# A change to a kernel

A Trainium2 kernel in raw Bass. Each change is traced through the code before it is run; then its result is given, and at the end why.

## The inputs

From the reference program:

~~~python
kernel_name = 'mk_flamingo_gated_d4_seqx_r8_4c2d30'
~~~

The reference program's inputs, by name, type and shape:

~~~text
x: float32 [16, 56, 256]
ctx_512: float32 [16, 1500, 64]
g_xattn: float32 [4]
g_ffn: float32 [4]
L0_xattn_Wq: float32 [256, 256]
L0_xattn_Wkv_expand: float32 [512, 64]
L0_xattn_Wout: float32 [256, 256]
L0_ffn_router_weight: float32 [64, 256]
L0_ffn_router_bias: float32 [64]
L0_ffn_expert_bias: float32 [64, 256]
L1_xattn_Wq: float32 [2048, 256]
L1_xattn_w_kc_q: float32 [16, 128, 192]
L1_xattn_w_kc_kv: float32 [16, 128, 64]
L1_xattn_W_qr: float32 [16, 192, 64]
L1_xattn_W_kr: float32 [16, 64, 64]
L1_xattn_Wo: float32 [256, 2048]
L1_ffn_w_gate: float32 [1024, 256]
L1_ffn_w_up: float32 [1024, 256]
L1_ffn_w_down: float32 [256, 1024]
L2_xattn_Wq: float32 [2048, 256]
L2_xattn_w_kc_q: float32 [16, 128, 192]
L2_xattn_w_kc_kv: float32 [16, 128, 64]
L2_xattn_W_qr: float32 [16, 192, 64]
L2_xattn_W_kr: float32 [16, 64, 64]
L2_xattn_Wo: float32 [256, 2048]
L2_ffn_SU_ug: float32 [256]
L2_ffn_SU_dp: float32 [1024]
L2_ffn_Wscale_ug: float32 [2048]
L2_ffn_Wscale_dp: float32 [256]
L2_ffn_W_up: float32 [1024, 256]
L2_ffn_W_gate: float32 [1024, 256]
L2_ffn_W_down: float32 [256, 1024]
L3_xattn_Wq: float32 [256, 256]
L3_xattn_Wkv_expand: float32 [512, 64]
L3_xattn_Wout: float32 [256, 256]
L3_ffn_router_w: float32 [8, 256]
L3_ffn_w_gate_up: float32 [8, 256, 1024]
L3_ffn_w_down: float32 [8, 512, 256]
L3_ffn_shared_gate_up: float32 [256, 1024]
L3_ffn_shared_down: float32 [512, 256]
~~~

## The kernel

This version passes the check below. Parts that the changes do not touch are left out, as marked.

~~~python
from contextlib import ExitStack
import numpy as np
import concourse.bass as bass
from concourse import mybir
F32 = mybir.dt.float32
F32R = mybir.dt.float32r
BF16 = mybir.dt.bfloat16
ACT = mybir.ActivationFunctionType
ALU = mybir.AluOpType
X = mybir.AxisListType.X
B, S, C = 16, 56, 256
T = B * S
TP = 2 * S
NT = T // TP
HALF = T // 2
CC = C // 128
LK, DC = 1500, 64
NH = 16
HP = NH // 2
HD = C // NH
SK = 64
KT, KP = 12, 125
# ... lines 23 to 28 stand in the diff
ROUND = 12582912.0
def constants():
    def tables(length, dim):
        inv = (1.0 / 10000.0 ** (np.arange(0, dim, 2, dtype=np.float32) / np.float32(dim))).astype(np.float32)
        f = np.arange(length, dtype=np.float32)[:, None] * inv[None, :]
        return np.repeat(np.cos(f), 2, -1).astype(np.float32), np.repeat(np.sin(f), 2, -1).astype(np.float32)
    def hadamard(n):
        h = np.ones((1, 1), np.float32)
        while h.shape[0] < n:
            h = np.block([[h, h], [h, -h]])
        return np.ascontiguousarray(h, np.float32)
    c = {"ident": np.eye(128, dtype=np.float32), "had256": hadamard(256), "had128": hadamard(128)}
    cos, sin = tables(LK, DC)
    signed = np.concatenate([-sin[:, :DC // 2], sin[:, DC // 2:]], 1)
    c["rope_k"] = np.stack([cos, signed]).reshape(2, KP, KT * DC)
    cos, sin = tables(S, DQ)
    i = np.arange(QT * 128) % DQ
    turned = np.where(i < DQ // 2, 1, -1).astype(np.float32) * sin[:, (i + DQ // 2) % DQ]
    c["rope_q"] = np.ascontiguousarray(
        np.stack([cos[:, i], turned])[:, :, :3 * 128].reshape(2, S, 3, 128).transpose(3, 0, 2, 1)).astype(np.float32)
    q, k = np.arange(128)[:, None] % 64, np.arange(SK)[None, :]
# ... lines 50 to 55 stand in the diff
    def __init__(self, eng, sem):
        self.eng, self.sem, self.n = eng, sem, 0
    def __call__(self, ins):
        self.n += 1
        ins.then_inc(self.sem, 1)
        self.eng.wait_ge(self.sem, self.n)
class Alloc:
    def __init__(self, nc, ctx, stage):
        self.nc, self.ctx, self.stage = nc, ctx, stage
    def sb(self, name, shape, dt=F32):
        return self.ctx.enter_context(self.nc.sbuf_tensor(f"{self.stage}_{name}", shape, dt))
    def ps(self, name, shape, dt=F32):
        return self.ctx.enter_context(self.nc.psum_tensor(f"{self.stage}_{name}", shape, dt))
    def sem(self, name):
        s = self.nc.alloc_semaphore(f"{self.stage}_{name}")
        USED.append(s)
        return s
# ... lines 73 to 77 left out
class Norm:
    def __init__(self, nc, a, g, turned=None):
# ... lines 80 to 85 left out
        self.turned = turned or a.ps("ln_turned", [128, 2, 512])
# ... lines 87 to 93 left out
    def vector(self, dve):
# ... lines 95 to 103 left out
        dve.scalar_tensor_tensor(out=self.shift[:, :], in0=self.mv[:, :, 0], scalar=-1.0,
                                 in1=self.rstd[:, :], op0=ALU.mult, op1=ALU.mult).then_inc(self.scale_ready, 1)
        dve.wait_ge(self.scale_ready, 2)
        for t in range(NT):
            dve.tensor_scalar(g.xn[:, t, :], g.x[:, t, :], self.rstd[:, t:t + 1], self.shift[:, t:t + 1],
                              ALU.mult, ALU.add).then_inc(self.xn_ready, 1)
    def scalar(self, act):
# ... lines 111 to 113 left out
        for t in range(NT):
            act.wait_ge(self.turned_ready, t + 1)
            act.copy(g.xnT[:, :, t * TP:(t + 1) * TP],
                     self.turned[:, t % 2, 0:2 * TP].rearrange("p (c n) -> p c n", c=CC)).then_inc(self.xnT_ready, 1)
# ... lines 118 to 127 left out
def begin(nc, g, d):
    with ExitStack() as ctx:
        a = Alloc(nc, ctx, "begin")
        came = a.sem("came")
        set_ = a.sem("set")
        done = a.sem("done")
        raw = a.sb("gates_raw", [128, 8])
        with nc.Block() as block:
            @block.sync
            def _(sp):
                sp.dma_start(g.x[:, :, :], d["x"].rearrange("(t p) c -> p t c", p=TP)).then_inc(came, 16)
                sp.dma_start(g.ident[:, :], d["ident"]).then_inc(came, 16)
                sp.dma_start(raw[:, 0:4], d["g_xattn"].partition_broadcast(128)).then_inc(came, 16)
                sp.dma_start(raw[:, 4:8], d["g_ffn"].partition_broadcast(128)).then_inc(came, 16)
            @block.vector
            def _(dve):
                dve.memset(g.eps[:, :], EPS).then_inc(set_, 1)
            @block.scalar
            def _(act):
                act.wait_ge(came, 64)
                act.activation(g.gates[:, :], raw[:, :], ACT.Tanh).then_inc(done, 1)
def finish(nc, g, out):
    with ExitStack() as ctx:
        a = Alloc(nc, ctx, "finish")
        stored = a.sem("stored")
        with nc.Block() as block:
            @block.sync
# ... lines 155 to 161 stand in the diff
        a = Alloc(nc, ctx, f"xattn{layer}")
        wq = a.sb("wq", [128, CC, C])
        wkv = a.sb("wkv", [DC, 2 * C])
        wo = a.sb("wo", [128, CC, C])
        ctxT = a.sb("ctxT", [DC, B, 2, SK])
        causal = a.sb("causal", [128, SK])
        headmask = a.sb("headmask", [128, 8])
        kT = a.sb("kT", [128, CC, B, SK])
        values = a.sb("values", [128, B, HP, 2, HD])
        qT = a.sb("qT", [128, CC, T + 8])
        keys = a.sb("keys", [128, 4, 8, SK])
        sc = a.sb("scores", [128, 2, NH, SK])
# ... lines 174 to 176 left out
        oT = a.sb("outT", [128, CC, T])
# ... lines 178 to 181 left out
        norm = Norm(nc, a, g)
        ps_a = a.ps("ps_a", [128, 2, 512])
        ps_t = a.ps("ps_t", [128, 2, 512])
        ps_o = a.ps("ps_o", [128, 512])
        ps_y = a.ps("ps_y", [128, 512])
        came = a.sem("came")
# ... lines 188 to 196 left out
        turned = a.sem("turned")
        wT_ready = a.sem("wT_ready")
        o_done = a.sem("o_done")
        o_taken = a.sem("o_taken")
        y_done = a.sem("y_done")
        x_done = a.sem("x_done")
        chain = a.sem("dve_chain")
        KV, VV, QQ = 4, 16, 4
        with nc.Block() as block:
            @block.sync
            def _(sp):
                sp.dma_start(wkv[:, :], d[f"L{layer}_kv"]).then_inc(came, 16)
                sp.dma_start(ctxT[:, :, :, :], d["ctx_first"].rearrange("d (b e k) -> d b e k", b=B, e=2)).then_inc(came, 16)
                sp.dma_start(wq[:, :, :], d[f"L{layer}_wq"].rearrange("(c p) n -> p c n", p=128)).then_inc(came, 16)
                sp.dma_start(wo[:, :, :], d[f"L{layer}_wo"].rearrange("(c p) n -> p c n", p=128)).then_inc(came, 16)
                sp.dma_start(causal[:, :], d["causal"]).then_inc(came, 16)
# ... lines 213 to 218 stand in the diff
                pool.memset(qT[:, :, T:T + 8], 0.0).then_inc(zeroed, 1)
                pool.wait_ge(came, 96)
                pool.wait_ge(taken, KV)
                for n in range(2 * B):
                    b, c = n // 2, n % 2
                    if n >= 4:
                        pool.wait_ge(scores_done, (n - 4) // 4 + 1)
                    pool.tensor_tensor(keys[:, n % 4, :, :],
                                       kT[:, c, b, :].unsqueeze(1).to_broadcast([128, 8, SK]),
                                       headmask[:, :].unsqueeze(2).to_broadcast([128, 8, SK]),
                                       ALU.mult).then_inc(keys_ready, 1)
            @block.tensor
            def _(pe):
# ... lines 232 to 246 left out
                pe.wait_ge(norm.xnT_ready, NT)
# ... lines 248 to 267 left out
                def output(p):
                    pe.wait_ge(weights_ready, p + 1)
                    for j in range(HP):
# ... lines 271 to 274 left out
                        if j % 4 == 3:
                            last.then_inc(turned, 1)
# ... lines 277 to 285 left out
                    last.then_inc(o_done, 1)
                def project(p):
                    pe.wait_ge(o_taken, p + 1)
                    if p >= 1:
                        pe.wait_ge(x_done, p)
# ... lines 291 to 293 left out
                    last.then_inc(y_done, 1)
# ... lines 295 to 302 left out
            def _(act):
# ... lines 304 to 311 left out
                for b in range(B):
# ... lines 313 to 315 left out
                    act.copy(values[64:128, b, :, 1, :], v[64:128, :, 1, :]).then_inc(taken, 1)
                    n += 1
                norm.scalar(act)
                for m in range(CC):
                    for h in range(2):
                        act.wait_ge(prod, n + 1)
                        act.mul(qT[:, m, h * HALF:(h + 1) * HALF], ps_a[:, n % 2, 0:HALF], HD ** -0.5).then_inc(taken, 1)
# ... lines 323 to 326 left out
                def take(p):
                    for h in range(2):
                        act.wait_ge(turned, 2 * p + h + 1)
                        if p >= 2 and h == 0:
                            act.wait_ge(o_done, p - 1)
                        act.copy(wT[:, p % 2, 4 * h:4 * h + 4, :],
                                 ps_t[:, h, :].rearrange("p (j n) -> p j n", j=4)).then_inc(wT_ready, 1)
                    act.wait_ge(o_done, p + 1)
# ... lines 335 to 342 left out
            def _(dve):
                norm.vector(dve)
                step = Chain(dve, chain)
                if magnitudes is not None:
                    dve.wait_ge(lanes_came, 16)
                    dve.tensor_reduce(magnitudes, lanes[:, :], X, ALU.add, apply_absolute_value=True).then_inc(lanes_summed, 1)
                def soft(p):
                    u = p % 2
                    dve.wait_ge(scores_done, p + 1)
                    if p >= 2:
                        dve.wait_ge(turned, 2 * p - 2)
# ... lines 354 to 369 left out
                def add(p):
# ... lines 371 to 380 left out
def top8_ffn(nc, g, d):
    E = 64
    gate = g.gates[0:TP, 4:5]
    with ExitStack() as ctx:
        a = Alloc(nc, ctx, "ffn0")
        rw = a.sb("rw", [128, CC, E])
# ... lines 387 to 393 left out
        top = a.sb("top", [TP, NT])
        wT = a.sb("wT", [E, NT, TP])
        y = a.sb("y", [TP, NT, C])
        norm = Norm(nc, a, g)
        ps_l = a.ps("ps_l", [128, 512])
        ps_t = a.ps("ps_t", [128, 2, 512])
        ps_y = a.ps("ps_y", [128, 2, 512])
        came = a.sem("came")
# ... lines 402 to 405 left out
        turned = a.sem("turned")
        wT_ready = a.sem("wT_ready")
        y_done = a.sem("y_done")
        y_taken = a.sem("y_taken")
        chain = a.sem("dve_chain")
        with nc.Block() as block:
            @block.sync
            def _(sp):
                sp.dma_start(rw[:, :, :], d["L0_rw"].rearrange("(c p) n -> p c n", p=128)).then_inc(came, 16)
                sp.dma_start(bias[:, :], d["L0_rb"].partition_broadcast(TP)).then_inc(came, 16)
                sp.dma_start(eb[:, :], d["L0_eb"]).then_inc(came, 16)
# ... lines 417 to 436 left out
            def _(act):
                norm.scalar(act)
                act.wait_ge(shifted, 1)
                act.activation(e[:, :, :], e[:, :, :], ACT.Exp).then_inc(exp_done, 1)
                for t in range(NT):
                    act.wait_ge(turned, t + 1)
                    act.copy(wT[:, t, :], ps_t[0:E, t % 2, 0:TP]).then_inc(wT_ready, 1)
            @block.vector
            def _(dve):
                norm.vector(dve)
                step = Chain(dve, chain)
                wide = lambda v: v.unsqueeze(2).to_broadcast([TP, NT, E])
# ... lines 449 to 472 left out
def wait_from(eng, sem, value):
    if not (isinstance(value, int) and value <= 0):
        eng.wait_ge(sem, value)
def latent_outputs(a):
    return dict(ps=a.ps("ps_fold", [128, 2, 512]), folded=a.sem("folded"), taken=a.sem("folded_taken"))
# ... lines 478 to 489 left out
def queries_plain(nc, g, d, q, fold):
    IC = DQ // 2
    with ExitStack() as ctx:
# ... lines 493 to 502 left out
        norm = Norm(nc, a, g)
# ... lines 504 to 507 left out
        came, came_o = a.sem("came"), a.sem("came_o")
        z_done, z_ready, y_done, y_ready, a_done, a_ready, q_done, q_taken = (
# ... lines 510 to 512 left out
            def _(sp):
                sp.dma_start(wqrT[:, :, :], d["L1_wqrT"].rearrange("r (h i) -> r h i", h=NH)).then_inc(came, 16)
                sp.dma_start(wkrT[:, :, :], d["L1_wkrT"].rearrange("r (h e) -> r h e", h=NH)).then_inc(came, 16)
                sp.dma_start(wcqT[:, :, :, :], d["L1_wcqT"].rearrange("i (u h k) -> i u h k", u=2, h=NH)).then_inc(came, 16)
                sp.dma_start(wq[:, :, :], d["L1_wq"].rearrange("k (h n) -> k h n", h=NH)).then_inc(came, 16)
                sp.dma_start(wkv[:, :, :], d["L1_wkv"].rearrange("k (h n) -> k h n", h=NH)).then_inc(came_o, 16)
                sp.dma_start(wo[:, :, :], d["L1_wo"].rearrange("k (h n) -> k h n", h=NH)).then_inc(came_o, 16)
# ... lines 520 to 579 left out
            def _(dve):
                norm.vector(dve)
def queries_roped(nc, g, d, q, fold):
    with ExitStack() as ctx:
# ... lines 584 to 594 left out
        norm = Norm(nc, a, g)
        f = latent_outputs(a)
        ps_g = a.ps("ps_g", [128, 2, 512])
        ps_q = a.ps("ps_q", [128, 2, 512])
        came, came_o = a.sem("came"), a.sem("came_o")
        zeroed, z_done, z_ready, g_done, g_ready, u_done, u_ready, q_done, q_taken, u_used = (
            a.sem(n) for n in ("zeroed", "z_done", "z_ready", "g_done", "g_ready", "u_done", "u_ready", "q_done", "q_taken", "u_used"))
        with nc.Block() as block:
            @block.sync
            def _(sp):
                sp.dma_start(wqrT[:, :, :, :], d["L2_wqrT"].rearrange("r (v h i) -> r v h i", v=2, h=NH)).then_inc(came, 16)
                sp.dma_start(wkrT[:, :, :], d["L2_wkrT"].rearrange("r (h e) -> r h e", h=NH)).then_inc(came, 16)
                sp.dma_start(wcq[:, :, :], d["L2_wcq"].rearrange("k (h i) -> k h i", h=NH)).then_inc(came, 16)
                sp.dma_start(wq[:, :, :], d["L2_wq"].rearrange("k (h n) -> k h n", h=NH)).then_inc(came, 16)
                sp.dma_start(rope[:, :, :, :], d["rope_q"]).then_inc(came, 16)
                sp.dma_start(wkv[:, :, :], d["L2_wkv"].rearrange("k (h n) -> k h n", h=NH)).then_inc(came_o, 16)
                sp.dma_start(wo[:, :, :], d["L2_wo"].rearrange("k (h n) -> k h n", h=NH)).then_inc(came_o, 16)
            @block.gpsimd
            def _(pool):
                pool.memset(z[:, :, :, :, :, :], 0.0).then_inc(zeroed, 1)
            @block.tensor
            def _(pe):
# ... lines 617 to 638 left out
                def wide(n):
                    j, h, t = n // 6, n // 3 % 2, n % 3
                    if n >= 2:
                        pe.wait_ge(u_ready, 2 * n - 2)
                    for c in range(CC):
                        at = (3 * j + t) * 128
                        last = pe.matmul(ps_g[:, n % 2, 0:HALF], G[:, c, at:at + 128], g.xnT[:, c, h * HALF:(h + 1) * HALF],
                                         start=(c == 0), stop=(c == CC - 1))
                    last.then_inc(u_done, 1)
# ... lines 648 to 693 left out
def latent_attention(nc, g, d, layer, q):
# ... lines 695 to 698 left out
    with ExitStack() as ctx:
# ... lines 700 to 703 left out
        rows = [a.sb(f"rows{u}", [KP, KT, DC]) for u in range(2)]
# ... lines 705 to 732 left out
        with nc.Block() as block:
            @block.sync
            def _(sp):
                ctx_rows = d["ctx"].rearrange("b (p n) -> p b n", p=KP)
                def load(b, u):
                    wait_from(sp, roped, b - 1)
                    sp.dma_start(raw[u][:, :, :].rearrange("p t e -> p (t e)"),
                                 ctx_rows[:, bass.ds(b, 1), :].rearrange("p b n -> p (b n)")).then_inc(raw_came[u], 16)
                sp.dma_start(rope[:, :, :, :], d["rope_k"].rearrange("v p (t e) -> p v t e", t=KT)).then_inc(tables, 16)
                each_batch(sp, load)
# ... lines 743 to 762 left out
            def _(pe):
# ... lines 764 to 806 left out
                def batch(b, u):
                    ahead = not (isinstance(b, int) and b == B - 1)
# ... lines 809 to 827 left out
            def _(act):
# ... lines 829 to 853 left out
                def batch(b, u):
                    ahead = not (isinstance(b, int) and b == B - 1)
# ... lines 856 to 874 left out
            def _(dve):
# ... lines 876 to 914 left out
                def batch(b, u):
                    first = isinstance(b, int) and b == 0
                    ahead = not (isinstance(b, int) and b == B - 1)
# ... lines 918 to 941 left out
def latent_output(nc, g, layer, q, fold):
    gate = g.gates[0:TP, layer:layer + 1]
    with ExitStack() as ctx:
        a = Alloc(nc, ctx, f"out{layer}")
        ps = a.ps("ps", [128, 2, 512])
        y_done, x_done = a.sem("y_done"), a.sem("x_done")
        with nc.Block() as block:
            @block.tensor
            def _(pe):
                for t in range(NT):
                    if t >= 2:
                        pe.wait_ge(x_done, t - 1)
                    for j in range(HP):
                        last = pe.matmul(ps[0:TP, t % 2, 0:C], q[:, j, t * TP:(t + 1) * TP], fold[:, j, :],
                                         start=(j == 0), stop=(j == HP - 1))
                    last.then_inc(y_done, 1)
            @block.vector
            def _(dve):
                for t in range(NT):
                    dve.wait_ge(y_done, t + 1)
                    dve.scalar_tensor_tensor(out=g.x[:, t, :], in0=ps[0:TP, t % 2, 0:C], scalar=gate, in1=g.x[:, t, :],
                                             op0=ALU.mult, op1=ALU.add).then_inc(x_done, 1)
# ... lines 964 to 980 left out
def ternary_ffn(nc, g, d):
    gate = g.gates[0:TP, 5:6]
    NF = FF // 128
    with ExitStack() as ctx:
# ... lines 985 to 1004 left out
        hT = a.sb("hT", [128, NF, TP])
# ... lines 1006 to 1008 left out
        ps_t = a.ps("ps_t", [128, 2, 512])
        ps_y = a.ps("ps_y", [128, 2, 512])
        norm = Norm(nc, a, g, ps_t)
        came, came_w = a.sem("came"), a.sem("came_w")
# ... lines 1013 to 1017 left out
        with nc.Block() as block:
            @block.sync
            def _(sp):
                sp.dma_start(wf[:, 0, :].rearrange("p (c n) -> p c n", c=CC), d["L1_gate"].rearrange("(c p) n -> p c n", p=128)).then_inc(came_w, 16)
                sp.dma_start(wf[:, 1, :].rearrange("p (c n) -> p c n", c=CC), d["L1_up"].rearrange("(c p) n -> p c n", p=128)).then_inc(came_w, 16)
                sp.dma_start(wf[:, 2, :].rearrange("p (c n) -> p c n", c=NF), d["L1_down"].rearrange("(c p) n -> p c n", p=128)).then_inc(came_w, 16)
                sp.dma_start(had256[:, :, :], d["had256"].rearrange("(c p) n -> p c n", p=128)).then_inc(came, 16)
                sp.dma_start(had128[:, :], d["had128"]).then_inc(came, 16)
                sp.dma_start(part[:, :], d["lanes"]).then_inc(came, 16)
            @block.gpsimd
            def _(pool):
                pool.memset(onesm[:, :], 1.0).then_inc(ready, 1)
                pool.tensor_copy(identb[:, :], g.ident[:, :]).then_inc(ready, 1)
            @block.tensor
            def _(pe):
# ... lines 1033 to 1054 left out
                def inner(t):
# ... lines 1056 to 1079 left out
                def down(t):
# ... lines 1081 to 1124 left out
            def _(dve):
# ... lines 1126 to 1165 left out
                def quantise(t):
# ... lines 1167 to 1171 left out
                    wide = xh[:, 0:4, :].rearrange("p a n -> p (a n)")
# ... lines 1173 to 1176 left out
                    dve.tensor_scalar(yq[:, :], wide, -ROUND, None, ALU.add).then_inc(yq_ready, 1)
                def add(t):
                    dve.wait_ge(o_done, t + 1)
                    dve.scalar_tensor_tensor(out=g.x[:, t, :], in0=ps_y[0:TP, 0, 0:C], scalar=s2[:, t:t + 1], in1=g.x[:, t, :],
                                             op0=ALU.mult, op1=ALU.add).then_inc(x_done, 1)
# ... lines 1182 to 1190 left out
def hadamard_ffn(nc, g, d):
    gate = g.gates[0:TP, 6:7]
    NF = FF // 128
    with ExitStack() as ctx:
# ... lines 1195 to 1207 left out
        hT = a.sb("hT", [128, NF, T])
        ps_u = a.ps("ps_u", [128, 2, 512])
        ps_g = a.ps("ps_g", [128, 2, 512])
        ps_d = a.ps("ps_d", [128, 2, 512])
        norm = Norm(nc, a, g)
        came = a.sem("came")
        (had_ready, wd_ready, fold_done, fold_ready, xr_done, xr_ready, u_done, g_done, s_ready, h_ready, y_done, x_done,
         pool_chain, chain) = (a.sem(n) for n in ("had_ready", "wd_ready", "fold_done", "fold_ready", "xr_done", "xr_ready",
                                                  "u_done", "g_done", "s_ready", "h_ready", "y_done", "x_done", "pool_chain", "dve_chain"))
        with nc.Block() as block:
            @block.sync
            def _(sp):
                chunks = lambda v: v.rearrange("(c p) n -> p c n", p=128)
                for dst, src in ((wd[:, :, :], chunks(d["L2_down"])), (had128[:, :], d["had128"]), (had256[:, :, :], chunks(d["had256"])),
                                 (su_ug[:, :], d["L2_su_ug"]), (su_dp[:, :], d["L2_su_dp"]), (sc_ug[:, :], d["L2_sc_ug"]),
                                 (sc_dp[:, :], d["L2_sc_dp"].partition_broadcast(128)),
                                 (wu[:, :, :], chunks(d["L2_up"])), (wg[:, :, :], chunks(d["L2_gate"]))):
                    sp.dma_start(dst, src).then_inc(came, 16)
            @block.gpsimd
            def _(pool):
                pool.wait_ge(came, 144)
                got = butterflies(pool, Chain(pool, pool_chain), wd[:, :, :], wd2[:, :, :])
                pool.memset(s[:, :, :], 0.0).then_inc(wd_ready, 1)
            @block.tensor
            def _(pe):
                pe.wait_ge(wd_ready, 1)
                for k in range(NF):
                    if k >= 2:
                        pe.wait_ge(fold_ready, k - 1)
                    pe.matmul(ps_d[:, k % 2, 0:C], had128[:, :], wd2[:, k, :], start=True, stop=True).then_inc(fold_done, 1)
                norm.tensor(pe)
                pe.wait_ge(norm.xnT_ready, NT)
# ... lines 1240 to 1249 left out
                for n in range(2 * NF):
                    m, h = n // 2, n % 2
                    if n >= 2:
                        pe.wait_ge(h_ready, n - 1)
                    for w, ps, done in ((wg, ps_g, g_done), (wu, ps_u, u_done)):
# ... lines 1255 to 1257 left out
                        last.then_inc(done, 1)
                pe.wait_ge(fold_ready, NF)
                pe.wait_ge(h_ready, 2 * NF)
                for t in range(NT):
                    if t >= 2:
                        pe.wait_ge(x_done, t - 1)
# ... lines 1264 to 1266 left out
                    last.then_inc(y_done, 1)
            @block.scalar
            def _(act):
                norm.scalar(act)
                for n in range(4):
                    m, h = n // 2, n % 2
                    act.wait_ge(xr_done, n + 1)
                    act.copy(xr[:, m, h * HALF:(h + 1) * HALF], ps_u[:, n % 2, 0:HALF]).then_inc(xr_ready, 1)
                act.wait_ge(had_ready, CC + 2)
                for n in range(2 * NF):
                    act.wait_ge(g_done, n + 1)
                    if n >= 2:
                        act.wait_ge(h_ready, n - 1)
                    act.activation(s[:, n % 2, :], ps_g[:, n % 2, 0:HALF], ACT.Silu, scale=sc_ug[:, NF + n // 2:NF + n // 2 + 1]).then_inc(s_ready, 1)
            @block.vector
            def _(dve):
                step = Chain(dve, chain)
                dve.wait_ge(came, 144)
                for c in range(CC):
                    dve.tensor_scalar(had256[:, c, :], had256[:, c, :], su_ug[:, c:c + 1], None, ALU.mult).then_inc(had_ready, 1)
                step(dve.tensor_scalar(sc_ug[:, :], sc_ug[:, :], 1.0 / 16.0, None, ALU.mult))
                dve.tensor_tensor(sc_ug[:, 0:NF], sc_ug[:, 0:NF], su_dp[:, :], ALU.mult).then_inc(had_ready, 1)
                dve.tensor_scalar(sc_dp[:, :], sc_dp[:, :], 1.0 / 32.0, None, ALU.mult).then_inc(had_ready, 1)
                dve.wait_ge(had_ready, CC + 2)
                for k in range(NF):
                    dve.wait_ge(fold_done, k + 1)
                    dve.tensor_tensor(wd[:, k, :], ps_d[:, k % 2, 0:C], sc_dp[:, :], ALU.mult).then_inc(fold_ready, 1)
                norm.vector(dve)
                dve.wait_ge(wd_ready, 1)
                for n in range(2 * NF):
                    m, h = n // 2, n % 2
                    dve.wait_ge(s_ready, n + 1)
                    dve.wait_ge(u_done, n + 1)
                    dve.scalar_tensor_tensor(out=hT[:, m, h * HALF:(h + 1) * HALF], in0=ps_u[:, n % 2, 0:HALF], scalar=sc_ug[:, m:m + 1],
                                             in1=s[:, n % 2, :], op0=ALU.mult, op1=ALU.mult).then_inc(h_ready, 1)
                for t in range(NT):
# ... lines 1303 to 1441 stand in the diff
        g.xnT = a.sb("xnT", [128, CC, T])
        g.ident = a.sb("ident", [128, 128])
        g.gates = a.sb("gates", [128, 8])
        g.eps = a.sb("eps", [128, 1])
        g.magnitudes = a.sb("magnitudes", [48, 1])
        begin(nc, g, d)
        stages = [lambda: causal_attention(nc, g, d, 0, g.magnitudes[:, :]), lambda: top8_ffn(nc, g, d),
# ... lines 1449 to 1459 stand in the diff
def layouts(i):
    f = lambda v: np.ascontiguousarray(v)
    r = {"x": f(i["x"].reshape(T, C)), "g_xattn": f(i["g_xattn"].reshape(1, 4)), "g_ffn": f(i["g_ffn"].reshape(1, 4))}
    first = i["ctx_512"][:, :SK].transpose(2, 0, 1)
    r["ctx_first"] = f(np.stack([first, first], 2).reshape(DC, B * 2 * SK))
    for n in (0, 3):
        r[f"L{n}_wq"] = f(i[f"L{n}_xattn_Wq"].T)
        r[f"L{n}_kv"] = f(i[f"L{n}_xattn_Wkv_expand"].T)
        r[f"L{n}_wo"] = f(i[f"L{n}_xattn_Wout"].T)
    r["L0_rw"] = f(i["L0_ffn_router_weight"].T)
    r["L0_rb"] = f(i["L0_ffn_router_bias"].reshape(1, 64))
    r["L0_eb"] = f(i["L0_ffn_expert_bias"])
    r["ctx"] = f(i["ctx_512"].reshape(B, LK * DC))
    for n in (1, 2):
        w = {k: i[f"L{n}_xattn_{k}"] for k in ("Wq", "w_kc_q", "w_kc_kv", "W_qr", "W_kr", "Wo")}
        r[f"L{n}_wq"] = f(w["Wq"].reshape(NH, HK, C).transpose(1, 0, 2).reshape(HK, NH * C))
# ... lines 1476 to 1482 left out
        else:
            half = DQ // 2
            turned = np.concatenate([wqrT[:, :, half:], wqrT[:, :, :half]], 2)
# ... lines 1486 to 1509 left out
~~~

## The check

Each version is built for the chip and then run in the instruction-level simulator with its race detector on. The run must end, and the outputs must be finite and agree with the reference within bounds. A version can fail by a data race, a semaphore race, a deadlock, NaN or inf, wrong values, a read of memory that it has not written, or a refusal by the build. The simulator fills memory that was never written with NaN and refuses most reads of bytes that still belong to an earlier tile.

## Change 1, to the kernel above

~~~diff
--- before.py
+++ after.py
@@ -23,6 +23,8 @@
 DQ = 192
 QT = NH * DQ // 128
 HK = 128
+NE, F3 = 8, 512
+SLOT_TILES = (T - NE) // 128 + NE
 FF = 1024
 EPS = 1e-5
 MASKED = -3.0e38
@@ -50,6 +52,8 @@
     c["causal"] = np.where(k <= q, 0.0, MASKED).astype(np.float32)
     c["headmask"] = (np.arange(128)[:, None] // HD == np.arange(8)[None, :]).astype(np.float32)
     c["lanes"] = (np.arange(48)[:, None] // 16 == np.arange(3)[None, :]).astype(np.float32)
+    c["before"] = (np.arange(TP)[:, None] < np.arange(TP)[None, :]).astype(np.float32)
+    c["numbers"] = np.arange(SLOT_TILES, dtype=np.float32).reshape(1, SLOT_TILES)
     c["later"] = np.tile(np.arange(8, dtype=np.float32), (128, 1))
     return c
 class Chain:
@@ -155,7 +159,7 @@
             def _(sp):
                 sp.dma_start(out.rearrange("(t p) c -> p t c", p=TP), g.x[:, :, :]).then_inc(stored, 16)
                 sp.wait_ge(stored, 16)
-def causal_attention(nc, g, d, layer, magnitudes=None):
+def causal_attention(nc, g, d, layer, magnitudes=None, ahead=None):
     gate = g.gates[0:TP, layer:layer + 1]
     NP = B // 2
     with ExitStack() as ctx:
@@ -213,6 +217,8 @@
                 sp.dma_start(headmask[:, :], d["headmask"]).then_inc(came, 16)
                 if magnitudes is not None:
                     sp.dma_start(lanes[:, :], d["L1_lanes"]).then_inc(lanes_came, 16)
+                if ahead is not None:
+                    ahead(sp)
             @block.gpsimd
             def _(pool):
                 pool.memset(values[:, :, :, :, :], 0.0).then_inc(zeroed, 1)
@@ -1303,139 +1309,293 @@
                     dve.wait_ge(y_done, t + 1)
                     dve.scalar_tensor_tensor(out=g.x[:, t, :], in0=ps_d[0:TP, t % 2, 0:C], scalar=gate, in1=g.x[:, t, :],
                                              op0=ALU.mult, op1=ALU.add).then_inc(x_done, 1)
+def experts_weights(nc, g):
+    a = Alloc(nc, g.ctx, "experts")
+    g.wgu = a.sb("wgu", [128, NE, CC, 2 * F3])
+    g.wgu_came = a.sem("wgu_came")
+def load_experts(g, d, sp):
+    for e in range(NE):
+        sp.dma_start(g.wgu[:, e, :, :], d["L3_gu"][e].rearrange("(c p) n -> p c n", p=128)).then_inc(g.wgu_came, 16)
 def experts_ffn(nc, g, d):
-    NE, F4 = 8, 4
+    F4 = F3 // 128
+    gate = g.gates[0:TP, 7:8]
     with ExitStack() as ctx:
         a = Alloc(nc, ctx, "ffn3")
         rw = a.sb("rw", [128, CC, NE])
         later = a.sb("later", [128, NE])
+        before = a.sb("before", [TP, TP])
+        numbers = a.sb("numbers", [1, SLOT_TILES])
+        ones = a.sb("ones", [TP, TP])
         lg = a.sb("lg", [TP, NT, NE])
-        eq = a.sb("eq", [TP, NT, NE])
+        own = a.sb("own", [TP, NT, NE])
         top = a.sb("top", [TP, NT])
         first = a.sb("first", [TP, NT])
-        coef = a.sb("coef", [TP, NT, NE])
+        cum = a.sb("cum", [TP, NT + 1, NE])
+        tiles = a.sb("tiles", [TP, NE])
+        ends = a.sb("ends", [TP, NE])
+        base = a.sb("base", [TP, NE])
+        slot = a.sb("slot", [TP, NT], mybir.dt.int32)
+        passed = a.sb("passed", [1, SLOT_TILES, NE])
+        of_tile = a.sb("of_tile", [1, SLOT_TILES])
+        of_tile_i = a.sb("of_tile_i", [1, SLOT_TILES], mybir.dt.int32)
         sg = a.sb("sg", [TP, NT])
-        xsT = a.sb("xsT", [128, CC, T])
-        wgu = a.sb("wgu", [128, 2, CC, FF])
-        wdn = a.sb("wdn", [128, 2, F4, C])
-        s = a.sb("s", [128, 2, HALF])
+        wdn = a.sb("wdn", [128, NE, F4, C])
+        wsgu = a.sb("wsgu", [128, CC, 2 * F3])
+        wsdn = a.sb("wsdn", [128, F4, C])
+        s = a.sb("s", [128, 2, 512])
         hT = a.sb("hT", [128, F4, T])
-        ps_l = a.ps("ps_l", [128, 512])
+        rows = a.sb("rows", [128, SLOT_TILES, C])
+        xT = a.sb("xT", [128, 2, CC, 128])
+        inner = a.sb("inner", [128, 2, F3])
+        innerT = a.sb("innerT", [128, 2, F4, 128])
+        norm = Norm(nc, a, g)
+        ps_d = a.ps("ps_d", [128, 2, 512])
         ps_u = a.ps("ps_u", [128, 2, 512])
         ps_g = a.ps("ps_g", [128, 2, 512])
-        ps_d = a.ps("ps_d", [128, 512])
-        norm = Norm(nc, a, g)
-        came = a.sem("came")
-        w_came = [a.sem(f"w_came{u}") for u in range(2)]
-        (l_done, top_ready, sg_ready, xs_ready, xs_turned, xsT_ready, g_done, u_done, s_ready, h_ready, y_done, x_done, chain) = (
-            a.sem(n) for n in ("l_done", "top_ready", "sg_ready", "xs_ready", "xs_turned", "xsT_ready", "g_done", "u_done",
-                               "s_ready", "h_ready", "y_done", "x_done", "dve_chain"))
-        NN = NE + 1
+        ps_t = norm.turned
+        (came, shared_came, wdn_came, cleared, zero_stored, l_done, top_ready, sg_ready, xs_ready, own_ready, places_done,
+         slots_ready, scattered, first_came, rest_came, g_done, u_done, s_ready, h_ready, turned, xT_ready, gate_done, up_done,
+         silu_done, inner_ready, inner_turned, innerT_ready, down_done, y_ready, y_stored, o_done, x_done, chain) = (
+            a.sem(n) for n in ("came", "shared_came", "wdn_came", "cleared", "zero_stored", "l_done", "top_ready", "sg_ready",
+                               "xs_ready", "own_ready", "places_done", "slots_ready", "scattered", "first_came", "rest_came",
+                               "g_done", "u_done", "s_ready", "h_ready", "turned", "xT_ready", "gate_done", "up_done", "silu_done",
+                               "inner_ready", "inner_turned", "innerT_ready", "down_done", "y_ready", "y_stored", "o_done", "x_done", "dve_chain"))
+        gathered = [a.sem(f"gathered{t}") for t in range(NT)]
+        sorted_x = nc.dram_tensor("sorted_x", (SLOT_TILES * 128, C), F32).ap()
+        sorted_y = nc.dram_tensor("sorted_y", (SLOT_TILES * 128, C), F32).ap()
+        tiled = lambda v: v.rearrange("(j p) c -> p j c", p=128)
+        UNITS = 2 * F4
         with nc.Block() as block:
             @block.sync
             def _(sp):
                 sp.dma_start(rw[:, :, :], d["L3_rw"].rearrange("(c p) n -> p c n", p=128)).then_inc(came, 16)
                 sp.dma_start(later[:, :], d["later"]).then_inc(came, 16)
-                for e in range(NN):
-                    if e >= 2:
-                        sp.wait_ge(y_done, (e - 1) * NT)
-                    gu = d["L3_gu"][e] if e < NE else d["L3_sgu"]
-                    dn = d["L3_dn"][e] if e < NE else d["L3_sdn"]
-                    sp.dma_start(wgu[:, e % 2, :, :], gu.rearrange("(c p) n -> p c n", p=128)).then_inc(w_came[e % 2], 16)
-                    sp.dma_start(wdn[:, e % 2, :, :], dn.rearrange("(c p) n -> p c n", p=128)).then_inc(w_came[e % 2], 16)
+                sp.dma_start(before[:, :], d["before"]).then_inc(came, 16)
+                sp.dma_start(numbers[:, :], d["numbers"]).then_inc(came, 16)
+                sp.dma_start(wsgu[:, :, :], d["L3_sgu"].rearrange("(c p) n -> p c n", p=128)).then_inc(shared_came, 16)
+                sp.dma_start(wsdn[:, :, :], d["L3_sdn"].rearrange("(c p) n -> p c n", p=128)).then_inc(shared_came, 16)
+                sp.wait_ge(cleared, 1)
+                sp.dma_start(tiled(sorted_x), rows[:, :, :]).then_inc(zero_stored, 16)
+                for e in range(NE):
+                    sp.dma_start(wdn[:, e, :, :], d["L3_dn"][e].rearrange("(c p) n -> p c n", p=128)).then_inc(wdn_came, 16)
+                sp.wait_ge(scattered, 16 * NT)
+                sp.dma_start(rows[:, 0:2, :], tiled(sorted_x)[:, 0:2, :]).then_inc(first_came, 16)
+                sp.dma_start(rows[:, 2:, :], tiled(sorted_x)[:, 2:, :]).then_inc(rest_came, 16)
+                for j in range(SLOT_TILES):
+                    sp.wait_ge(y_ready, j + 1)
+                    sp.dma_start(tiled(sorted_y)[:, j, :], rows[:, j, :]).then_inc(y_stored, 16)
+            @block.gpsimd
+            def _(pool):
+                pool.memset(ones[:, :], 1.0).then_inc(cleared, 1)
+                pool.memset(rows[:, :, :], 0.0).then_inc(cleared, 1)
+                pool.wait_ge(zero_stored, 16)
+                pool.wait_ge(xs_ready, NT)
+                pool.wait_ge(slots_ready, 1)
+                for t in range(NT):
+                    pool.indirect_dma_start(out=sorted_x, out_offset=bass.IndirectOffsetOnAxis(ap=slot[:, t:t + 1], axis=0),
+                                            in_=g.xn[:, t, :], in_offset=None).then_inc(scattered, 16)
+                pool.wait_ge(y_stored, 16 * SLOT_TILES)
+                for t in range(NT):
+                    pool.indirect_dma_start(out=g.xn[:, t, :], out_offset=None, in_=sorted_y,
+                                            in_offset=bass.IndirectOffsetOnAxis(ap=slot[:, t:t + 1], axis=0)).then_inc(gathered[t], 16)
             @block.tensor
             def _(pe):
                 norm.tensor(pe)
-                pe.wait_ge(came, 32)
+                pe.wait_ge(came, 64)
                 for t in range(NT):
                     pe.wait_ge(norm.xnT_ready, t + 1)
                     for c in range(CC):
-                        last = pe.matmul(ps_l[0:TP, t * NE:(t + 1) * NE], g.xnT[:, c, t * TP:(t + 1) * TP], rw[:, c, :],
+                        last = pe.matmul(ps_d[0:TP, 0, t * NE:(t + 1) * NE], g.xnT[:, c, t * TP:(t + 1) * TP], rw[:, c, :],
                                          start=(c == 0), stop=(c == CC - 1))
                 last.then_inc(l_done, 1)
-                for t in range(NT):
-                    pe.wait_ge(xs_ready, t + 1)
+                def shared_unit(n):
+                    m, h = n // 2, n % 2
+                    if n >= 2:
+                        pe.wait_ge(h_ready, n - 1)
+                    for off, ps, done in ((0, ps_g, g_done), (F3, ps_u, u_done)):
+                        for c in range(CC):
+                            last = pe.matmul(ps[:, n % 2, 0:HALF], wsgu[:, c, off + m * 128:off + (m + 1) * 128],
+                                             g.xnT[:, c, h * HALF:(h + 1) * HALF], start=(c == 0), stop=(c == CC - 1))
+                        last.then_inc(done, 1)
+                pe.wait_ge(shared_came, 32)
+                shared_unit(0)
+                shared_unit(1)
+                pe.wait_ge(own_ready, 1)
+                pe.wait_ge(cleared, 1)
+                wide = lambda v: v.rearrange("p t e -> p (t e)")
+                pe.matmul(ps_d[0:TP, 1, 0:NT * NE], before[:, :], wide(own[:, :, :]), start=True, stop=False)
+                pe.matmul(ps_d[0:TP, 1, 0:NT * NE], ones[:, :], wide(cum[:, 0:NT, :]), start=False, stop=True)
+                pe.matmul(ps_d[0:TP, 1, NT * NE:(NT + 1) * NE], ones[:, :], cum[:, NT, :], start=True, stop=True).then_inc(places_done, 1)
+                for n in range(2, UNITS):
+                    shared_unit(n)
+                def turn(j):
+                    pe.wait_ge(first_came if j < 2 else rest_came, 16)
+                    if j >= 1:
+                        pe.wait_ge(xT_ready, j)
+                    for c in range(CC):
+                        last = pe.transpose(ps_t[:, 0, c * 128:(c + 1) * 128], rows[:, j, c * 128:(c + 1) * 128], g.ident[:, :])
+                    last.then_inc(turned, 1)
+                def gate_up(j):
+                    expert = pe.value_load(of_tile_i[0:1, j:j + 1], min_val=0, max_val=NE - 1)
+                    pe.wait_ge(xT_ready, j + 1)
+                    if j >= 2:
+                        pe.wait_ge(inner_ready, j - 1)
+                    for off, ps, done in ((0, ps_g, gate_done), (F3, ps_u, up_done)):
+                        for c in range(CC):
+                            w = g.wgu[:, bass.ds(expert, 1), c, off:off + F3].rearrange("p e n -> p (e n)")
+                            last = pe.matmul(ps[:, j % 2, :], xT[:, j % 2, c, :], w, start=(c == 0), stop=(c == CC - 1))
+                        last.then_inc(done, 1)
+                    return expert
+                def turn_inner(j):
+                    pe.wait_ge(inner_ready, j + 1)
+                    if j >= 1:
+                        pe.wait_ge(innerT_ready, j)
+                    for k in range(F4):
+                        last = pe.transpose(ps_t[:, 1, k * 128:(k + 1) * 128], inner[:, j % 2, k * 128:(k + 1) * 128], g.ident[:, :])
+                    last.then_inc(inner_turned, 1)
+                def down(j, expert):
+                    pe.wait_ge(innerT_ready, j + 1)
+                    if j >= 2:
+                        pe.wait_ge(y_ready, j - 1)
+                    for k in range(F4):
+                        w = wdn[:, bass.ds(expert, 1), k, :].rearrange("p e n -> p (e n)")
+                        last = pe.matmul(ps_d[:, j % 2, 0:C], innerT[:, j % 2, k, :], w, start=(k == 0), stop=(k == F4 - 1))
+                    last.then_inc(down_done, 1)
+                pe.wait_ge(slots_ready, 2)
+                pe.wait_ge(g.wgu_came, 16 * NE)
+                pe.wait_ge(wdn_came, 16 * NE)
+                pe.wait_ge(h_ready, UNITS)
+                turn(0)
+                experts = []
+                for j in range(SLOT_TILES + 2):
+                    if j + 1 < SLOT_TILES:
+                        turn(j + 1)
+                    if j < SLOT_TILES:
+                        experts.append(gate_up(j))
+                    if 1 <= j <= SLOT_TILES:
+                        turn_inner(j - 1)
+                    if j >= 2:
+                        down(j - 2, experts[j - 2])
+                for t in range(NT):
                     if t >= 2:
-                        pe.wait_ge(xsT_ready, t - 1)
-                    for c in range(CC):
-                        last = pe.transpose(norm.turned[:, t % 2, c * TP:(c + 1) * TP], g.xn[:, t, c * 128:(c + 1) * 128],
-                                            g.ident[0:TP, 0:TP])
-                    last.then_inc(xs_turned, 1)
-                pe.wait_ge(xsT_ready, NT)
-                n = 0
-                for e in range(NN):
-                    xT = xsT if e < NE else g.xnT
-                    pe.wait_ge(w_came[e % 2], 32 * (e // 2 + 1))
-                    for m in range(F4):
-                        for h in range(2):
-                            if n >= 2:
-                                pe.wait_ge(h_ready, n - 1)
-                            for off, ps, done in ((0, ps_g, g_done), (FF // 2, ps_u, u_done)):
-                                for c in range(CC):
-                                    last = pe.matmul(ps[:, n % 2, 0:HALF], wgu[:, e % 2, c, off + m * 128:off + (m + 1) * 128],
-                                                     xT[:, c, h * HALF:(h + 1) * HALF], start=(c == 0), stop=(c == CC - 1))
-                                last.then_inc(done, 1)
-                            n += 1
-                    pe.wait_ge(h_ready, n)
-                    for t in range(NT):
-                        wait_from(pe, x_done, e * NT + t)
-                        for k in range(F4):
-                            last = pe.matmul(ps_d[0:TP, 0:C], hT[:, k, t * TP:(t + 1) * TP], wdn[:, e % 2, k, :],
-                                             start=(k == 0), stop=(k == F4 - 1))
-                        last.then_inc(y_done, 1)
+                        pe.wait_ge(x_done, t - 1)
+                    else:
+                        pe.wait_ge(y_ready, SLOT_TILES)
+                    for k in range(F4):
+                        last = pe.matmul(ps_d[0:TP, t % 2, 0:C], hT[:, k, t * TP:(t + 1) * TP], wsdn[:, k, :],
+                                         start=(k == 0), stop=(k == F4 - 1))
+                    last.then_inc(o_done, 1)
             @block.scalar
             def _(act):
                 norm.scalar(act)
                 act.wait_ge(top_ready, 1)
                 act.activation(sg[:, :], top[:, :], ACT.Sigmoid).then_inc(sg_ready, 1)
-                for t in range(NT):
-                    act.wait_ge(xs_turned, t + 1)
-                    act.copy(xsT[:, :, t * TP:(t + 1) * TP], norm.turned[:, t % 2, 0:2 * TP].rearrange("p (c n) -> p c n", c=CC)).then_inc(xsT_ready, 1)
-                for n in range(2 * F4 * NN):
+                for n in range(UNITS):
                     act.wait_ge(g_done, n + 1)
                     if n >= 2:
                         act.wait_ge(h_ready, n - 1)
-                    act.activation(s[:, n % 2, :], ps_g[:, n % 2, 0:HALF], ACT.Silu).then_inc(s_ready, 1)
+                    act.activation(s[:, n % 2, 0:HALF], ps_g[:, n % 2, 0:HALF], ACT.Silu).then_inc(s_ready, 1)
+                act.wait_ge(h_ready, UNITS)
+                def take_turned(j):
+                    act.wait_ge(turned, j + 1)
+                    if j >= 2:
+                        act.wait_ge(up_done, j - 1)
+                    act.copy(xT[:, j % 2, :, :], ps_t[:, 0, 0:CC * 128].rearrange("p (c n) -> p c n", c=CC)).then_inc(xT_ready, 1)
+                def take_inner(j):
+                    act.wait_ge(inner_turned, j + 1)
+                    if j >= 2:
+                        act.wait_ge(down_done, j - 1)
+                    act.copy(innerT[:, j % 2, :, :], ps_t[:, 1, :].rearrange("p (k n) -> p k n", k=F4)).then_inc(innerT_ready, 1)
+                take_turned(0)
+                for j in range(SLOT_TILES + 1):
+                    if j + 1 < SLOT_TILES:
+                        take_turned(j + 1)
+                    if j < SLOT_TILES:
+                        act.wait_ge(gate_done, j + 1)
+                        if j >= 2:
+                            act.wait_ge(inner_ready, j - 1)
+                        act.activation(s[:, j % 2, :], ps_g[:, j % 2, :], ACT.Silu).then_inc(silu_done, 1)
+                    if j >= 1:
+                        take_inner(j - 1)
             @block.vector
             def _(dve):
                 step = Chain(dve, chain)
                 norm.vector(dve)
-                dve.wait_ge(came, 32)
+                dve.wait_ge(came, 64)
                 dve.wait_ge(l_done, 1)
                 wide = lambda v: v.unsqueeze(2).to_broadcast([TP, NT, NE])
                 lat = later[0:TP, :].unsqueeze(1).to_broadcast([TP, NT, NE])
-                step(dve.tensor_copy(lg[:, :, :], ps_l[0:TP, 0:NT * NE].rearrange("p (t e) -> p t e", e=NE)))
+                step(dve.tensor_copy(lg[:, :, :], ps_d[0:TP, 0, 0:NT * NE].rearrange("p (t e) -> p t e", e=NE)))
                 dve.tensor_reduce(top[:, :], lg[:, :, :], X, ALU.max).then_inc(top_ready, 1)
                 dve.wait_ge(top_ready, 1)
-                step(dve.tensor_tensor(eq[:, :, :], lg[:, :, :], wide(top[:, :]), ALU.is_lt))
-                step(dve.scalar_tensor_tensor(out=eq[:, :, :], in0=eq[:, :, :], scalar=float(NE), in1=lat, op0=ALU.mult, op1=ALU.add))
-                step(dve.tensor_reduce(first[:, :], eq[:, :, :], X, ALU.min))
-                step(dve.tensor_tensor(coef[:, :, :], lat, wide(first[:, :]), ALU.is_equal))
-                step(dve.tensor_scalar(coef[:, :, :], coef[:, :, :], g.gates[0:TP, 7:8], None, ALU.mult))
+                step(dve.tensor_tensor(own[:, :, :], lg[:, :, :], wide(top[:, :]), ALU.is_lt))
+                step(dve.scalar_tensor_tensor(out=own[:, :, :], in0=own[:, :, :], scalar=float(NE), in1=lat, op0=ALU.mult, op1=ALU.add))
+                step(dve.tensor_reduce(first[:, :], own[:, :, :], X, ALU.min))
+                step(dve.memset(cum[:, 0, :], 0.0))
+                step(dve.tensor_tensor(own[:, :, :], lat, wide(first[:, :]), ALU.is_equal))
+                for t in range(NT - 1):
+                    step(dve.tensor_tensor(cum[:, t + 1, :], cum[:, t, :], own[:, t, :], ALU.add))
+                dve.tensor_tensor(cum[:, NT, :], cum[:, NT - 1, :], own[:, NT - 1, :], ALU.add).then_inc(own_ready, 1)
                 dve.wait_ge(sg_ready, 1)
                 for t in range(NT):
                     dve.tensor_scalar(g.xn[:, t, :], g.xn[:, t, :], sg[:, t:t + 1], None, ALU.mult).then_inc(xs_ready, 1)
-                n = 0
-                for e in range(NN):
-                    for m in range(F4):
-                        for h in range(2):
-                            dve.wait_ge(s_ready, n + 1)
-                            dve.wait_ge(u_done, n + 1)
-                            if m == 0 and h == 0:
-                                wait_from(dve, y_done, e * NT)
-                            dve.tensor_tensor(hT[:, m, h * HALF:(h + 1) * HALF], ps_u[:, n % 2, 0:HALF], s[:, n % 2, :],
-                                              ALU.mult).then_inc(h_ready, 1)
-                            n += 1
-                    for t in range(NT):
-                        dve.wait_ge(y_done, e * NT + t + 1)
-                        wait_from(dve, x_done, (e - 1) * NT + t + 1)
-                        c = coef[:, t, e:e + 1] if e < NE else g.gates[0:TP, 7:8]
-                        dve.scalar_tensor_tensor(out=g.x[:, t, :], in0=ps_d[0:TP, 0:C], scalar=c, in1=g.x[:, t, :],
-                                                 op0=ALU.mult, op1=ALU.add).then_inc(x_done, 1)
+                def shared_unit(n):
+                    m, h = n // 2, n % 2
+                    dve.wait_ge(s_ready, n + 1)
+                    dve.wait_ge(u_done, n + 1)
+                    dve.tensor_tensor(hT[:, m, h * HALF:(h + 1) * HALF], ps_u[:, n % 2, 0:HALF], s[:, n % 2, 0:HALF],
+                                      ALU.mult).then_inc(h_ready, 1)
+                shared_unit(0)
+                shared_unit(1)
+                dve.wait_ge(places_done, 1)
+                counts = ps_d[0:TP, 1, NT * NE:(NT + 1) * NE]
+                step(dve.tensor_scalar(tiles[:, :], counts, 1.0 / 128, 127.0 / 256, ALU.mult, ALU.add))
+                step(dve.tensor_scalar(tiles[:, :], tiles[:, :], ROUND, -ROUND, ALU.add, ALU.add))
+                step(dve.tensor_copy(ends[:, 0:1], tiles[:, 0:1]))
+                for e in range(1, NE):
+                    step(dve.tensor_tensor(ends[:, e:e + 1], ends[:, e - 1:e], tiles[:, e:e + 1], ALU.add))
+                step(dve.tensor_tensor(base[:, :], ends[:, :], tiles[:, :], ALU.subtract))
+                step(dve.tensor_scalar(base[:, :], base[:, :], 128.0, None, ALU.mult))
+                step(dve.tensor_tensor(lg[:, :, :], ps_d[0:TP, 1, 0:NT * NE].rearrange("p (t e) -> p t e", e=NE),
+                                       base[:, :].unsqueeze(1).to_broadcast([TP, NT, NE]), ALU.add))
+                step(dve.tensor_tensor(lg[:, :, :], lg[:, :, :], own[:, :, :], ALU.mult))
+                step(dve.tensor_reduce(first[:, :], lg[:, :, :], X, ALU.add))
+                dve.tensor_copy(slot[:, :], first[:, :]).then_inc(slots_ready, 1)
+                step(dve.tensor_tensor(passed[:, :, :], ends[0:1, :].unsqueeze(1).to_broadcast([1, SLOT_TILES, NE]),
+                                       numbers[:, :].unsqueeze(2).to_broadcast([1, SLOT_TILES, NE]), ALU.is_le))
+                step(dve.tensor_reduce(of_tile[:, :], passed[:, :, :], X, ALU.add))
+                dve.tensor_scalar(of_tile_i[:, :], of_tile[:, :], float(NE - 1), None, ALU.min).then_inc(slots_ready, 1)
+                for n in range(2, UNITS):
+                    shared_unit(n)
+                def take_down(j):
+                    dve.wait_ge(down_done, j + 1)
+                    dve.wait_ge(turned, j + 1)
+                    dve.tensor_copy(rows[:, j, :], ps_d[:, j % 2, 0:C]).then_inc(y_ready, 1)
+                for j in range(SLOT_TILES):
+                    dve.wait_ge(silu_done, j + 1)
+                    dve.wait_ge(up_done, j + 1)
+                    if j >= 2:
+                        dve.wait_ge(inner_turned, j - 1)
+                    dve.tensor_tensor(inner[:, j % 2, :], ps_u[:, j % 2, :], s[:, j % 2, :],
+                                      ALU.mult).then_inc(inner_ready, 1)
+                    if j >= 2:
+                        take_down(j - 2)
+                take_down(SLOT_TILES - 2)
+                take_down(SLOT_TILES - 1)
+                for t in range(NT):
+                    dve.wait_ge(o_done, t + 1)
+                    dve.scalar_tensor_tensor(out=g.x[:, t, :], in0=ps_d[0:TP, t % 2, 0:C], scalar=gate, in1=g.x[:, t, :],
+                                             op0=ALU.mult, op1=ALU.add).then_inc(x_done, 1)
+                for t in range(NT):
+                    dve.wait_ge(gathered[t], 16)
+                    dve.wait_ge(x_done, t + 1)
+                    dve.scalar_tensor_tensor(out=g.x[:, t, :], in0=g.xn[:, t, :], scalar=gate, in1=g.x[:, t, :],
+                                             op0=ALU.mult, op1=ALU.add).then_inc(x_done, 1)
 def program(nc, d, out, upto=8):
     USED.clear()
     with ExitStack() as ctx:
         g = Shared()
+        g.ctx = ctx
         a = Alloc(nc, ctx, "all")
         g.x = a.sb("x", [TP, NT, C])
         g.xn = a.sb("xn", [TP, NT, C])
@@ -1449,11 +1609,14 @@
                   lambda: latent_layer(nc, g, d, 1, queries_plain),
                   lambda: ternary_ffn(nc, g, d),
                   lambda: latent_layer(nc, g, d, 2, queries_roped), lambda: hadamard_ffn(nc, g, d),
-                  lambda: causal_attention(nc, g, d, 3), lambda: experts_ffn(nc, g, d)]
+                  lambda: causal_attention(nc, g, d, 3, ahead=lambda sp: load_experts(g, d, sp)),
+                  lambda: experts_ffn(nc, g, d)]
         for n, stage in enumerate(stages[:upto]):
             stage()
             if n in (2, 5):
                 clear_semaphores(nc)
+            if n == 5:
+                experts_weights(nc, g)
         finish(nc, g, out)
 class Shared:
     pass
~~~

### Trace

1. The hunks in order.
- Constants: `NE, F3 = 8, 512`. T = 896, so `SLOT_TILES` = 888 // 128 + 8 = 14.
- `constants()`: new `before` [112,112] and `numbers` [1,14].
- `causal_attention`: new argument `ahead`, called at the end of the sync queue.
- `experts_weights` and `load_experts`: `g.wgu` [128,8,2,1024] and semaphore `wgu_came`.
- `experts_ffn`: rewritten as a sort by expert, with DRAM `sorted_x` and `sorted_y`, an indirect scatter and gather, `rows` [128,14,256], and PSUM `ps_d`, `ps_u`, `ps_g` and `norm.turned`.
- `program`: `g.ctx`, the `ahead` lambda, and `experts_weights` after stage 5.

2. Prefetch. Is `wgu_came` cleared after it is counted? The order is `clear_semaphores(nc)` at n == 5, then `experts_weights`. Stage 6 issues eight loads, 8 × 16 = 128, and stage 7 has `pe.wait_ge(g.wgu_came, 16 * NE)` = 128. No clear follows. The tile lives in `g.ctx`, so stage 6 cannot release it. This is sound.

3. Space. `wgu` takes 65536 bytes per partition. The large stage 7 tiles are wdn 32768, wsgu 8192, wsdn 4096, s 4096, hT 14336, rows 14336, xT 2048, inner 4096 and innerT 4096, together 88064. The printed shared tiles add about 24 KiB and the small ones under 3 KiB. That is about 176 KiB, against the roughly 208 KiB usable which the Trainium skill's SBUF page gives. The Norm scratch lines are left out. PSUM has four pairs of banks, which makes 8 of 8.

4. New constants. `before` and `numbers` reach SBUF through `d["before"]` and `d["numbers"]`, as `later` does. `came` receives rw, later, before and numbers, which is 64, and both `pe` and `dve` wait for 64. This closes.

5. Clearing `rows`. The lines on GpSimd are:
`pool.memset(ones[:, :], 1.0).then_inc(cleared, 1)`
`pool.memset(rows[:, :, :], 0.0).then_inc(cleared, 1)`
So `cleared` reads 1 when `ones` is written and 2 when `rows` is written. The sync queue has:
`sp.wait_ge(cleared, 1)`
`sp.dma_start(tiled(sorted_x), rows[:, :, :]).then_inc(zero_stored, 16)`
Does value 1 cover `rows`? It does not. The first increment comes from the memset of `ones`, 112 elements per partition. The memset of `rows` covers 14 × 256 = 3584 elements per partition and may still run, or not have begun. Is there another order from that memset to the store? Before the store, sync issues only six loads, none of which waits on Pool. The pool's `wait_ge(zero_stored, 16)` points the other way, from the store to Pool. Nothing orders the write of `rows` before the DMA read. So this is an unordered write and read of the same SBUF bytes.

6. What that read returns. On a chip, if the DMA overtakes the memset, it copies bytes never written by this stage, perhaps NaN, into the padding slots of `sorted_x`. Only rows named by `slot` are overwritten by the scatter. Padding would then enter the transposes. That is a later consequence; the unordered pair exists on every schedule, whatever the values.

7. PE's use of the same semaphore: `pe.wait_ge(cleared, 1)` before the matmul that reads `ones`. The first increment is exactly that write, so value 1 suffices there.

8. Placement matmuls. Logits go into bank 0 of `ps_d`, and places into bank 1, columns 0:64 and 64:72. The first pair has `start=True, stop=False` then `start=False, stop=True`. The third starts in the same bank after the first group is complete, so clearing the written bits costs nothing. DVE reads after `places_done`, and down(0) and down(1) come after `pe.wait_ge(slots_ready, 2)`, issued after those reads. This holds.

9. Arithmetic. Is tiles = round(count/128 + 127/256) a ceiling? Count 0 gives 0.496, so 0; 1 gives 0.504, so 1; 128 gives 1.496, so 1; 129 gives 1.504, so 2. The sum is at most 14. `of_tile` counts ends ≤ j and is clipped to 7, inside the bounds of `value_load`.

10. Scatter and gather. The scatter waits for `zero_stored` 16, `xs_ready` 8 and `slots_ready` 1. Reloading `rows` waits for `scattered` 128. The gather waits for `y_stored` 16 × 14 = 224, and each gather has its own semaphore. Slots are unique, since each token has its own rank. These order correctly, apart from step 5.

11. Expert pipeline, for deadlock. In PE trip j = 0: turn(1), gate_up(0). In trip 2: turn(3) needs `xT_ready` 3, from take_turned(2), which waits `up_done` 1, given by gate_up(0). gate_up(2) needs `inner_ready` 1; turn_inner(1) needs `inner_ready` 2; down(0) needs `innerT_ready` 1. DVE at j = 2 needs `inner_turned` 1, given in trip 1, then takes down(0). In the last trip, j = 15, down(13) needs `innerT_ready` 14 and `y_ready` 12, from take_down(11) at DVE j = 13. No cycle appears. Writes of `rows[:, j, :]` wait for `turned` j + 1.

12. Tail. Shared outputs wait for `y_ready` 14, then `x_done` t − 1 for t ≥ 2. The final adds wait for `gathered[t]` 16 and `x_done` t + 1. No fault is found here.

13. Weighing. The unordered memset of `rows` against its DMA store is certain to be unsynchronised, and it comes near the start of the last stage. NaN from the stale bytes is possible but depends on timing, and the detector concerns itself with the missing order. The forecast is a data race on `rows` in SBUF, from a wait one increment short.

Verdict before the run: it fails with a data race (chance of passing: 4 in 100).

### Result

The version failed with a data race.

~~~text
RaceCondition: Single-core race (core 0)
READ(ffn3_rows) without proper synchronization with prior op WRITE(ffn3_rows) which is Pool instruction #217, but this READ is only synchronized with Pool instructions through #216. The current op is SDMA packets on HWDGE queue of SP (qSPDynamicHW) engines 0,1,2,3,4,5,6,7,8,9,10,11,12,13,14,15 (#96 on engine 0).
Prior Instruction I-8725 :  PL Memset out=[dt.float32@ffn3_rows_set:[[3584, 128], [1, 3584]]] mode=Const constant=0  update:S[ffn3_cleared]++1
Current Instruction I-8682 :  SP DMACopy wait:S[ffn3_cleared]>=1 out=[dt.float32@sorted_x_set:[[256, 128], [32768, 14], [1, 256]]] in=[dt.float32@ffn3_rows_set:[[3584, 128], [256, 14], [1, 256]]] queue=qSPDynamicHW mode=Copy oob_is_err=True cce_op=AluOpType.bypass single_packet=False ant_dge_precooked=True  update:S[ffn3_zero_stored]+=16
~~~

## Trying a fix

Step 5 found this fault. The READ of `ffn3_rows` is sync's store into `sorted_x`, whose `S[ffn3_cleared]>=1` covers Pool only through #216, the memset of `ones`; the memset of `rows` is #217. Its increment makes the count 2, so the store has to wait for 2.

~~~diff
--- before.py
+++ after.py
@@ -1375,5 +1375,5 @@
                 sp.dma_start(wsgu[:, :, :], d["L3_sgu"].rearrange("(c p) n -> p c n", p=128)).then_inc(shared_came, 16)
                 sp.dma_start(wsdn[:, :, :], d["L3_sdn"].rearrange("(c p) n -> p c n", p=128)).then_inc(shared_came, 16)
-                sp.wait_ge(cleared, 1)
+                sp.wait_ge(cleared, 2)
                 sp.dma_start(tiled(sorted_x), rows[:, :, :]).then_inc(zero_stored, 16)
                 for e in range(NE):
~~~

With the wait at 2, the zeros of `rows` are complete before the store reads them, so the padding slots of `sorted_x` hold zeros. Pool raises `cleared` twice before it waits for `zero_stored`, so no cycle arises, and `pe.wait_ge(cleared, 1)` still covers `ones`. No space is added. The risk lies in what the first stop hid: the eight scatters into one DRAM tensor, the runtime expert index and the pipeline's numbers. Their printed waits close, so a pass is likely. Chance of passing: 87 in 100.

The patched version passed the check.

The run confirms the patch in the simulator with its race detector; the patched version was not run on a chip. It cures the fault: the store now follows the write that it reads, and `sp.wait_ge(cleared, 2)` is the exact count. The store and the eight `wdn` loads queued behind it now also wait for the memset of `rows`.

## Why change 1 failed

The rule is in the page "Trainium Architecture — The Big Picture" of the Trainium skill: engines run in parallel and synchronize only through semaphores. By itself a wait orders only the writes whose increments its count needs, and what is ordered before them. A reader of a later write must count to that write's increment or be ordered behind it by another chain. Nothing protected these lines before the change, because `rows`, `cleared` and the store to `sorted_x` are all new in it.

On a chip the store could copy old bytes of `rows`. The scatter then overwrites every slot that holds a token, and the gather reads only those, so finite leftovers stay in padding rows whose results are never gathered. Non-finite leftovers would enter the PE transposes beside real tokens; whether they spread was not run.

The trace in hindsight. The forecast before the first run was right, and step 5 decided it. Recounted: 888 // 128 + 8 = 14 tiles, 88064 bytes of large tiles, six loads before the store, `scattered` 16 × 8 = 128, `y_stored` 16 × 14 = 224. Step 6, on NaN in the padding, is a guess that no run shows, and the step itself calls it a later consequence. The check refuses most reads of bytes that still belong to an earlier tile, and the step left that out. Step 3 left out the Norm scratch and said so. The pass of the patched version, which differs in one wait, bears out step 7 in the simulator: `cleared` at 1 is enough for PE.

To carry over. When several compute instructions on one engine raise the same semaphore, number their increments in issue order and check that each consumer waits for at least the count given by the last write it reads, unless another chain orders the two. Here 1 was enough for `ones` but not for `rows`.
